# A change to a kernel

A Trainium2 kernel in raw Bass. Each change is traced through the code before it is run; then its result is given, and at the end why.

## The inputs

From the reference program:

~~~python
kernel_name = 'mk_adaln_ffn_d2_seqx_r8_230b3b'
~~~

The reference program's inputs, by name, type and shape:

~~~text
x: float32 [8, 256, 128]
itok_B_0_2: int32 [8]
itok_B_0_8: int32 [8]
L0_cond_W1: float32 [128, 32]
L0_cond_b1: float32 [32]
L0_cond_v: float32 [32]
L0_ffn_gate_weight: float32 [8, 128]
L0_ffn_w1: float32 [8, 512, 128]
L0_ffn_b1: float32 [8, 512]
L0_ffn_w2: float32 [8, 128, 512]
L0_ffn_b2: float32 [8, 128]
L1_cond_W1: float32 [10, 128, 32]
L1_cond_b1: float32 [10, 32]
L1_cond_W2: float32 [10, 32, 128]
L1_cond_b2: float32 [10, 128]
L1_cond_gamma: float32 [10, 128]
L1_cond_beta: float32 [10, 128]
L1_ffn_gate_w: float32 [128, 8]
L1_ffn_w1: float32 [8, 128, 512]
L1_ffn_b1: float32 [8, 512]
L1_ffn_w2: float32 [8, 512, 128]
L1_ffn_b2: float32 [8, 128]
L1_ffn_gamma: float32 [128]
L1_ffn_beta: float32 [128]
~~~

## The kernel

This version passes the check below. Parts that the changes do not touch are left out, as marked.

~~~python
import numpy as np
import concourse.bass as bass
from concourse import mybir
from contextlib import ExitStack
F32 = mybir.dt.float32
F32R = mybir.dt.float32r
BF16 = mybir.dt.bfloat16
F16 = mybir.dt.float16
I32 = mybir.dt.int32
U32 = mybir.dt.uint32
ACT = mybir.ActivationFunctionType
ALU = mybir.AluOpType
AX = mybir.AxisListType
B, S, D, E, H, A = 8, 256, 128, 8, 512, 32
N = B * S
NT = N // 128
# ... lines 17 to 19 left out
BIG = 1.0e30
EPS = 1e-5
GA = 3
TA = GA * 4
# ... lines 24 to 29 stand in the diff
XP = 256.0
NR = 8
FULL = [(0, 2), (0,)]
AT = {
# ... lines 34 to 75 left out
    "yo": 1.3,
# ... lines 77 to 79 left out
    "weigh": 5.0,
    "moe": 2.2,
}
LAG = 3
NH = 4
NTMP = 3
# ... lines 86 to 92 stand in the diff
    "rank": 12.8, "e": 13.0, "w": 16.6, "x2T": 12.9, "x2a": 13.2, "cT": 20.5, "scatter": 2.0,
}
LATE = {
    "h": 1.5, "act_h": 1.5, "xa": 3.3, "stats": 3.6, "rstd": 4.4, "s1": 5.5, "s2": 7.0, "stats2": 8.5, "rstd2": 9.4,
    "n2": 11.2, "nT": 13.5, "xn": 12.9, "nb": 15.35, "hi": 14.6, "lo": 15.8, "lg": 15.3, "d": 14.5, "top": 14.7,
# ... lines 98 to 100 left out
def step_order():
    out = []
    for p in range(2):
        out += [(0, e, g, e) for g in range(GA) for e in (2 * p, 2 * p + 1)]
# ... lines 105 to 113 left out
def build_adaln_ffn(nc, t, out):
    STEPS = step_order()
    NS0 = 32
    US = 4 * NS0
    UD = US + 2 * NTL
    UNITS = [("dense", s, c) for s in range(NS0) for c in range(4)]
# ... lines 120 to 126 left out
    RES = [("dense", s) for s in range(NS0)] + [("tile", i) for i in range(NTL)] + [("dense", s) for s in range(NS0, NS0 + E)]
    res_of = {x: q for q, x in enumerate(RES)}
    def last_unit(q):
        kind, v = RES[q]
        return unit0(v) + 3 if kind == "dense" else US + 2 * v + 1
    with ExitStack() as ctx:
        def sb(name, shape, dt=F32):
            return ctx.enter_context(nc.sbuf_tensor(name, shape, dt))
        def sem(name):
            return ctx.enter_context(nc.semaphore(name))
        scr = [nc.dram_tensor(f"gates{i}", [NT, E, 128], F32, kind="Internal").ap() for i in range(2)]
# ... lines 138 to 174 left out
        gw1 = sb("gw1", [D, E])
# ... lines 176 to 190 left out
        xh = sb("xh", [128, 2, N // 2], F16)
        xl = sb("xl", [128, 2, N // 2], F16)
# ... lines 193 to 195 left out
        ml = hr[:, B * 128 + S:B * 128 + 2 * S]
        xbh = sb("xbh", [128, 512], F16)
        xbl = sb("xbl", [128, 512], F16)
# ... lines 199 to 207 stand in the diff
        OB = sb("OB", [128, TA, E], BF16)
# ... lines 209 to 221 stand in the diff
        tef = sb("tef", [128, 2, NTL])
# ... lines 223 to 229 stand in the diff
        mo = sb("mo", [128, 2, D])
        whl = sb("whl", [128, 2 * E * 512], F16)
        wh = whl[:, 0:E * 512].rearrange("p (e n) -> p e n", e=E)
        wl = whl[:, E * 512:2 * E * 512].rearrange("p (e n) -> p e n", e=E)
        w2 = sb("w2", [128, E, 512])
        w2s = w2[:, :, :].rearrange("p e n -> p (e n)").bitcast(F16).rearrange("p (e n) -> p e n", e=E)
        yg = whl[:, :].bitcast(F32)[:, 0:2 * TA * D].rearrange("p (k d) -> p k d", d=D)
# ... lines 237 to 241 left out
        fgc = sb("fgc", [D, 2])
# ... lines 243 to 259 left out
        iota8 = sb("iota8", [128, 4, E])
# ... lines 261 to 263 left out
        bank = [ctx.enter_context(nc.psum_tensor(f"bank{i}", [128, 512], F32)) for i in range(8)]
        ld = {}
# ... lines 266 to 273 left out
        s_m2 = sem("s_m2")
# ... lines 275 to 282 left out
        s_w16h = sem("s_w16h")
        s_w16 = sem("s_w16")
        s_w2b = [sem(f"s_w2b{e}") for e in range(E)]
# ... lines 286 to 302 stand in the diff
        t_b2 = sem("t_b2")
        s_ab = sem("s_ab")
        s_raw = [sem(f"s_raw{i}") for i in range(2)]
# ... lines 306 to 308 left out
        s_gtb = [sem(f"s_gtb{i}") for i in range(GA)]
# ... lines 310 to 368 left out
        def at(q, pos, fn):
            Q[q].append((pos, len(Q[q]), fn))
        def spread(q, who, pos, step, parts):
# ... lines 372 to 382 left out
        def is_split(u):
            kind, v, c = UNITS[u]
# ... lines 385 to 390 left out
        def slot_free(eng, u):
            if nsp[u] > NH:
                eng.wait_ge(s_m2, split_units[nsp[u] - 1 - NH] + 1)
# ... lines 394 to 403 left out
        nha = np.cumsum(HIA).tolist()
        nhd = np.cumsum([s and not x for s, x in zip(SPLIT, HIA)]).tolist()
        def after(name, g):
            return PLACE[g].get(name, AT.get(name))
        terms = []
        kept = sorted(range(ND), key=lambda s: (STEPS[s][2], s))
        for s in range(NS0 + E):
            if s >= ND:
                terms.append((unit0(s) + 4 + LAG + AT["term"], "y", s))
            else:
# ... lines 414 to 420 stand in the diff
        for g in range(GA):
            terms.append((WP[4 * g + 3] + AT["moe"] + 0.8, "moe", g))
        terms.sort(key=lambda x: x[0])
# ... lines 424 to 429 left out
        def group_of(kind, v):
            return STEPS[v][2] if kind == "y" else v
# ... lines 432 to 462 left out
        def tpos(i):
            return max(US - 0.4 + 0.05 * i, US + 2 * i - 5 + AT["tile"])
# ... lines 465 to 469 left out
        misc.sort(key=lambda x: x[0])
        HOLD = {"xa": 4.5, "nb": 1.6, "moe": 7.5, "bis": 1.8, "rk": 2.0}
        mb, held = {}, [(-1e9, None), (-1e9 + 1, None)]
# ... lines 473 to 483 left out
        def tile_number(eng, name, i):
            if (name, "ready") not in regs:
                eng.wait_ge(t_te, 1)
# ... lines 487 to 497 left out
        def pe_m1(u):
            kind, v, c = UNITS[u]
            o = bank[u % 4]
            def fn(pe):
                if kind == "tile":
# ... lines 503 to 505 left out
                    if c == 0:
                        pe.wait_ge(t_xl, v + 1)
# ... lines 508 to 540 left out
        def result_read(eng, q):
            kind, v = RES[q]
            if kind == "tile":
                eng.wait_ge(t_yo, v + 1)
# ... lines 545 to 548 left out
        def pe_m2(u):
            kind, v, c = UNITS[u]
            q = res_of[(kind, v)]
            o = bank[4 + q % 2]
            def fn(pe):
# ... lines 554 to 561 left out
                if kind == "tile":
# ... lines 563 to 573 left out
                    last.then_inc(s_m2, 1)
# ... lines 575 to 578 left out
                if layer == 1 and e == 0 and c == 0:
                    pe.wait_ge(s_w2f, E)
                if not SPLIT[u]:
                    j = FULL[layer].index(c)
                    pe.matmul(o[:, :], w2[:, e, j * 128:j * 128 + 128], h32[:, nfull[u] % NH, :], start=(c == 0), stop=(c == 3))\
                        .then_inc(s_m2, 1)
# ... lines 585 to 595 left out
                pe.matmul(o[:, :], w_h, b_, start=False, stop=(c == 3)).then_inc(s_m2, 1)
            return fn
        def act_gelu(u):
            kind, v, c = UNITS[u]
            def fn(act):
# ... lines 601 to 603 left out
                if not SPLIT[u] and nfull[u] >= NH:
                    act.wait_ge(s_m2, full_units[nfull[u] - NH] + 1)
                if kind == "tile":
                    for k in range(2):
                        last = act.activation(bank[u % 4][:, k * TS:k * TS + TS], bank[u % 4][:, k * TS:k * TS + TS],
                                              ACT.Gelu, bias=b1f[1][:, 2 * c + k:2 * c + k + 4 * (E - 1) + 1][:, bass.ds(r, 1)],
                                              scale=1.0 / (WS * XS))
# ... lines 611 to 614 left out
                act.activation(o, bank[u % 4][:, :],
                               ACT.Gelu if layer else ACT.Gelu_apprx_tanh,
                               bias=b1f[layer][:, e * 4 + c:e * 4 + c + 1],
                               scale=1.0 / (WS * XS) if layer else 1.0 / (WS * XP)).then_inc(s_g, 1)
            return fn
        def hi_part(q, u):
            def fn(eng):
                eng.wait_ge(s_g, u + 1)
                slot_free(eng, u)
                dst = h16[:, slot(u), :]
                if q == "act":
                    eng.activation(dst, bank[u % 4][:, :], ACT.Copy, scale=HS).then_inc(s_hia, 1)
                else:
                    eng.tensor_scalar(dst, bank[u % 4][:, :], HS, None, ALU.mult).then_inc(s_hid, 1)
            return fn
        def lo_part(u):
            def fn(dve):
                if HIA[u]:
                    dve.wait_ge(s_hia, nha[u])
                else:
                    dve.wait_ge(s_hid, nhd[u])
                slot_free(dve, u)
                dve.scalar_tensor_tensor(l16[:, slot(u), :], bank[u % 4][:, :], HS, h16[:, slot(u), :],
                                         ALU.mult, ALU.subtract).then_inc(s_lo, 1)
# ... lines 639 to 653 left out
        def keep(s):
            def fn(act):
                act.wait_ge(s_m2, 4 * s + 4)
                act.activation(ysv[:, s, :], bank[4 + s % 2][:, :], ACT.Copy).then_inc(s_ysv, 1)
# ... lines 658 to 660 left out
        def gated(i, v):
            def fn(dve):
# ... lines 663 to 670 left out
                else:
                    q = res_of[("dense", v)]
                    dve.wait_ge(s_m2, last_unit(q) + 1)
# ... lines 674 to 678 left out
        def copied(i, kind, v):
            def fn(act):
                if i >= NTMP:
                    act.wait_ge(s_acc, i - NTMP + 1)
                act.wait_ge(m_x2T, v + 1)
                act.activation(tmp[:, i % NTMP, :], bank[mb[("x2T", v)][0]][:, :], ACT.Copy).then_inc(s_tma, 1)
            return fn
        def add(i, kind, v):
            g = group_of(kind, v)
            def fn(eng):
# ... lines 689 to 694 left out
                eng.tensor_tensor(a, a, tmp[:, i % NTMP, :], ALU.add).then_inc(s_acc, 1)
            return fn
        def add_moe(i, g):
            def fn(dve):
                dve.wait_ge(t_moe, 4 * g + 4)
                dve.wait_ge(s_ab, g + 1)
                dve.wait_ge(s_acc, i)
                a = acc[:, g * 512:g * 512 + 512]
                dve.tensor_tensor(a, a, bank[mb[("moe", g)][0]][:, :], ALU.add).then_inc(s_acc, 1)
            return fn
        def add_b2(g):
            def fn(dve):
                dve.wait_ge(t_b2, g + 1)
                dve.wait_ge(s_acc, max(done0[g], where[("x2", g)] + 1))
                a = acc[:, g * 512:g * 512 + 512]
                dve.tensor_tensor(a, a, bank[mb[("b2", g)][0]][:, :], ALU.add).then_inc(s_ab, 1)
# ... lines 711 to 713 left out
        for i, (pos, kind, v) in enumerate(terms):
# ... lines 715 to 725 left out
        def load_gates(j):
# ... lines 727 to 729 left out
            def fn(sp):
# ... lines 731 to 737 left out
                sp.dma_start(Gs[:, j % NGS, :].rearrange("q (t p) -> q t p", t=4),
                             src.to_broadcast([128, 4, 128])).then_inc(s_G[j % NGS], 16)
# ... lines 740 to 749 left out
        def w_free(k):
            return -50.0 + 2 * k if k < 4 else -20.0 + 6.0 * (k - 4)
# ... lines 752 to 765 left out
            def fn(sp):
                if k >= 2:
                    raw_read(sp, k - 2)
                src = t["w_0"][:, k, :] if k < NL else t["w_1"][:, ORDER16[k - NL], :]
                sp.dma_start(wraw[:, k % 2, :], src).then_inc(s_raw[k % 2], 16)
            return fn
        def scale_w(k):
            def fn(eng):
                eng.wait_ge(s_raw[k % 2], loaded(k))
                raw = wraw[:, k % 2, :]
                if k == 0:
                    eng.activation(raw, raw, ACT.Copy, scale=WS).then_inc(s_ws, 1)
                else:
                    eng.tensor_scalar(raw, raw, WS, None, ALU.mult).then_inc(s_ws, 1)
# ... lines 780 to 783 left out
        def high_w(k):
            raw = wraw[:, k % 2, :]
            w2r, w2h, _ = w2_parts(k)
            def by_act(act):
                act.wait_ge(s_ws, k + 1)
                act.activation(wh[:, k, :], raw[:, 0:512], ACT.Copy)
                act.activation(w2h, w2r, ACT.Copy).then_inc(s_wh, 1)
# ... lines 791 to 795 left out
        def low_w(k):
            raw = wraw[:, k % 2, :]
            w2r, w2h, w2l = w2_parts(k)
            def fn(pool):
                pool.wait_ge(s_wh, k + 1)
                pool.tensor_tensor(wl[:, k, :], raw[:, 0:512], wh[:, k, :], ALU.subtract).then_inc(s_w, 1)
                if NF:
                    pool.tensor_scalar(w2[:, k, 0:NF * 128], raw[:, 512:512 + NF * 128], HS, None, ALU.mult)
                pool.tensor_tensor(w2l, w2r, w2h, ALU.subtract).then_inc(s_wv, 1)
            return fn
        last_kept = max(where[("y", s)] for s in range(ND))
        def w16_high(k):
            e = ORDER16[k - NL]
            def fn(act):
                act.wait_ge(s_raw[k % 2], loaded(k))
                act.wait_ge(*in_tmp(last_kept))
                act.activation(w16[:, e * 2048:e * 2048 + 1024], wraw[:, k % 2, :], ACT.Copy, scale=WS).then_inc(s_w16h, 1)
            return fn
        def w16_low(k):
            e = ORDER16[k - NL]
            def fn(dve):
                dve.wait_ge(s_w16h, k - NL + 1)
                dve.scalar_tensor_tensor(w16[:, e * 2048 + 1024:e * 2048 + 2048], wraw[:, k % 2, :], WS,
                                         w16[:, e * 2048:e * 2048 + 1024], ALU.mult, ALU.subtract).then_inc(s_w16, 1)
            return fn
        for k in range(NL + E):
            if k < NL:
                at("act" if k == 0 else "pool", EX[0] - 0.5 if k == 0 else w_free(k) + 0.1, scale_w(k))
                at("act" if k == 0 else "pool", EX[0] - 0.4 if k == 0 else w_free(k) + 0.2, high_w(k))
                at("pool", w_free(k) + 0.3, low_w(k))
            else:
                at("act", w_pos(k) + AT["w16h"], w16_high(k))
                at("dve", w_pos(k) + AT["w16l"], w16_low(k))
            if k:
                at("sp", -60.0 + k if k < 2 else w_pos(k - 2) + AT["raw"], load_w(k))
        def load_w2b(e):
            def fn(sp):
                if e == 0:
                    sp.wait_ge(s_m2, US)
# ... lines 835 to 847 stand in the diff
            load_sem(f"x{g}")
        load_sem("mask")
        def load_x(eng, g):
# ... lines 851 to 859 left out
        def pool_loads(pool):
            pool.wait_ge(t_zm, 1)
# ... lines 862 to 871 left out
            act.dma_start(identb[:, :], t["identb"]).then_inc(ld["identb"], 16)
            act.dma_start(gw0[:, :], t["gw0"]).then_inc(ld["g0"], 16)
            act.dma_start(b1f[0][:, :], t["b1_0"]).then_inc(ld["g0"], 16)
# ... lines 875 to 881 stand in the diff
                sp.dma_start(b2T[i][:, :], t[f"b2T_{i}"]).then_inc(ld["bias"], 16)
            sp.dma_start(b2f[:, :], t["b2_1"]).then_inc(ld["bias"], 16)
            sp.dma_start(b1f[1][:, :], t["b1_1"]).then_inc(ld["bias"], 16)
            sp.dma_start(gw1[:, :], t["gw1"]).then_inc(ld["gw1"], 16)
            sp.dma_start(fgc[:, :], t["fgc"]).then_inc(ld["fgc"], 16)
# ... lines 887 to 901 stand in the diff
                    sp.wait_ge(m_one, 3)
                r = sp.value_load(lid[0:1, b:b + 1], min_val=0, max_val=LANGS - 1)
                sp.dma_start(cw1[:, b, :], t["cw1"][bass.ds(r, 1), :, :].rearrange("a p c -> p (a c)")).then_inc(ld["lang"], 16)
                sp.dma_start(cb1[:, b:b + 1], t["cb1"][bass.ds(r, 1), :].rearrange("a p -> p a")).then_inc(ld["lang"], 16)
                sp.dma_start(cw2[0:A + 1, b, :], t["cw2"][bass.ds(r, 1), :, :].rearrange("a p c -> p (a c)"))\
                    .then_inc(ld["lang"], 16)
            return fn
        def sp_scales(sp):
            sp.wait_ge(p_no, B)
            for b in range(B):
                r = sp.value_load(lid[0:1, b:b + 1], min_val=0, max_val=LANGS - 1)
                sp.dma_start(gbc[:, b, :], t["gbc"][bass.ds(r, 1), :].to_broadcast([128, 2 * D])).then_inc(ld["lang"], 16)
        def behind(k):
# ... lines 915 to 921 stand in the diff
        EB = [0, 1, 2, 3, 4, 5, 4, 5]
        kinds = {}
        def mask_kind(eng, name, b):
# ... lines 925 to 929 left out
            return bass.ds(kinds[name][b], 1)
# ... lines 931 to 989 left out
            def fn(pe):
                o = misc_bank(pe, ("pt", b))
                pe.wait_ge(p_no, b + 1)
                for j in range(2):
                    last = pe.transpose(o[:, j * 128:j * 128 + 128], ptm[:, b % 2, j * 128:j * 128 + 128], ident[:, :])
                last.then_inc(p_tr, 1)
# ... lines 996 to 1007 left out
        def evac(b):
            def fn(act):
                act.wait_ge(p_tr, b + 1)
                if b >= 2:
                    act.wait_ge(p_lg, b - 1)
                    act.wait_ge(p_x, b - 1)
                act.activation(pT[:, b % 2, :], bank[mb[("pt", b)][0]][:, 0:256], ACT.Copy).then_inc(p_ev, 1)
# ... lines 1015 to 1031 left out
        def xsplit(b):
            def fn(dve):
                dve.wait_ge(p_ev, b + 1)
                o_h = xh[:, b // 4, (b % 4) * S:(b % 4) * S + S]
                o_l = xl[:, b // 4, (b % 4) * S:(b % 4) * S + S]
                src = bank[mb[("pt", b)][0]][:, 0:256]
                link(dve, "dve", dve.tensor_scalar(o_h, src, XP, None, ALU.mult))
                dve.scalar_tensor_tensor(o_l, src, XP, o_h, ALU.mult, ALU.subtract).then_inc(p_x, 1)
            return fn
        def logcopy(b):
            def fn(dve):
                dve.wait_ge(p_lg, b + 1)
                dve.tensor_copy(L32[:, 2 * b * E:2 * b * E + 2 * E], bank[mb[("pl", b)][0]][:, 0:2 * E]).then_inc(p_lc, 1)
# ... lines 1045 to 1055 left out
        def act_prologue(act):
# ... lines 1057 to 1060 left out
            act.activation(attn, bank[0][:, :], ACT.Tanh, bias=b1c[:, :]).then_inc(p_th, 1)
            act.wait_ge(p_off, 1)
            act.wait_ge(p_sc, 2)
            act.activation(rows, bank[6][0:B, 0:S], ACT.Copy).then_inc(p_row, 1)
            act.activation(cl[:, :], bank[6][0:B, 0:S], ACT.Identity, bias=off_t[:, 2:3]).then_inc(p_row, 1)
        def act_exponent(i):
            def fn(act):
# ... lines 1068 to 1070 left out
                for l in range(2):
                    act.activation(ET(i)[:, l * S:l * S + S], bank[EB[i]][:, l * S:l * S + S], ACT.Exp,
                                   bias=scol[:, l * B + i:l * B + i + 1], scale=-1.0).then_inc(p_ex, 1)
# ... lines 1074 to 1081 left out
        def dve_prologue(dve):
# ... lines 1083 to 1087 left out
            dve.tensor_scalar(vz[:, :], vm[:, :], vc[:, 0:1], None, ALU.mult).then_inc(p_v, 1)
# ... lines 1089 to 1096 left out
            dve.wait_ge(t_zm, 2)
# ... lines 1098 to 1105 left out
            dve.tensor_tensor(ml[0:B, :], mrow, mh[0:B, :].bitcast(F32), ALU.subtract).then_inc(p_m, 1)
# ... lines 1107 to 1128 left out
            def fn(pe):
                o = misc_bank(pe, ("bis", r))
                if r == 0:
                    pe.wait_ge(p_one, 1)
                pe.wait_ge(b_cnt, r + 1)
                n = 3 if r > 1 else 1
                pe.matmul(o[:, 0:n], onesb[:, :], cnt3[:, r % 2, 0:n], start=True, stop=True).then_inc(b_sum, 1)
# ... lines 1136 to 1174 left out
        def gates0_ev(act):
            act.wait_ge(b_gt, 1)
            act.activation(gT0[:, :], bank[mb[("gT0", 0)][0]][:, 0:128], ACT.Copy,
                           scale=1.0 / (WS * HS)).then_inc(b_ev, 1)
# ... lines 1179 to 1184 left out
        def mid(g):
            m = M0[g]
            def pe_h(pe):
                o = misc_bank(pe, ("h", g))
                if g == 0:
                    pe.wait_ge(ld["lang"], 16 * 4 * B)
# ... lines 1191 to 1195 left out
            def act_h(act):
                o = bank[mb[("h", g)][0]]
                act.wait_ge(m_h, g + 1)
                if g == 0:
                    act.wait_ge(ld["lang"], 16 * 4 * B)
# ... lines 1201 to 1203 left out
                for i in range(2):
                    b = 2 * g + i
                    act.activation(hTs[0:A, i * S:i * S + S], o[0:A, i * S:i * S + S], ACT.Relu,
                                   bias=cb1[:, b:b + 1]).then_inc(m_hs, 1)
# ... lines 1208 to 1235 left out
                def fn(pool):
                    pool.wait_ge(ready, g + 1)
                    link(pool, "pool", pool.tensor_scalar(rs[:, k, :], mv[:, k, :, 1], EPS, None, ALU.add))
                    pool.tensor_tensor(rs[:, k, :], rs[:, k, :], mhalf[:, :], ALU.pow).then_inc(done, 1)
                return fn
            def dve_s1(dve):
                o = bank[mb[("xa", g)][0]]
                dve.wait_ge(m_mv, g + 1)
                if g == 0:
                    dve.wait_ge(ld["lang"], 16 * 4 * B)
# ... lines 1246 to 1272 left out
            def dve_z(dve):
# ... lines 1274 to 1276 left out
                    dve.wait_ge(m_nT, g)
                for i in range(4):
                    last = dve.tensor_scalar(n2f[:, i * 128:i * 128 + 128], x2[:, i * 128:i * 128 + 128], mv[:, 1, i, 0:1],
# ... lines 1280 to 1286 stand in the diff
                for i in range(4):
                    last = pe.transpose(o[:, i * 128:i * 128 + 128], xn32[:, i * 128:i * 128 + 128], ident[:, :])
# ... lines 1289 to 1299 stand in the diff
                pe.wait_ge(m_x2, g + 1)
                for i in range(4):
                    last = pe.transpose(o[:, i * 128:i * 128 + 128], x2[:, i * 128:i * 128 + 128], ident[:, :])
# ... lines 1303 to 1309 left out
            def act_xn(act):
                o = bank[mb[("nT", g)][0]]
                if g == 0:
                    act.wait_ge(ld["fgc"], 16)
# ... lines 1314 to 1317 left out
                act.activation(xn32[:, :], o[:, :], ACT.Identity, bias=fgc[:, 1:2], scale=fgc[:, 0:1]).then_inc(m_xn, 1)
            def dve_split(dve):
                dve.wait_ge(m_xn, g + 1)
                link(dve, "dve", dve.tensor_scalar(xbh[:, :], xn32[:, :], XS, None, ALU.mult))
                dve.scalar_tensor_tensor(xbl[:, :], xn32[:, :], XS, xbh[:, :], ALU.mult, ALU.subtract).then_inc(m_sp, 1)
            def pe_lg(pe):
                o = misc_bank(pe, ("lg", g))
                if g == 0:
                    pe.wait_ge(ld["gw1"], 16)
# ... lines 1327 to 1340 left out
            def choice():
# ... lines 1342 to 1345 left out
                def _(dve):
                    dve.wait_ge(m_d, g + 1)
                    if g == 0:
                        dve.wait_ge(ld["iota8"], 16)
# ... lines 1350 to 1355 left out
                def _(dve):
                    dve.tensor_tensor(dd[:, :], mx8[:, :, 1], mx8[:, :, 0], ALU.subtract).then_inc(m_dd, 1)
                    for i in range(4):
                        last = dve.max_index(ix8[:, i, :], mx8[:, i, :], lg[:, i, :])
                    return last
# ... lines 1361 to 1372 left out
                    def _(dve):
                        ins = dve.tensor_tensor(OB[:, sl, :], OH[:, 0, sl, :], OH[:, 1, sl, :], ALU.add)
                        ins.then_inc(m_oh, 1)
                        return ins
# ... lines 1377 to 1381 left out
            def weights():
# ... lines 1383 to 1386 left out
                def _(dve):
                    dve.wait_ge(m_oh, g + 1)
                    dve.wait_ge(m_e, g + 1)
                    return dve.tensor_scalar(c4[:, :, 0], ee[:, :], 1.0, None, ALU.add)
                @part
                def _(dve):
                    return dve.reciprocal(shares(0), c4[:, :, 0])
                @part
                def _(dve):
                    return dve.tensor_tensor(shares(1), ee[:, :], shares(0), ALU.mult)
                @part
                def _(dve):
                    if g:
                        dve.wait_ge(m_cT, g)
                    w = wA[:, sl, :] if g < GA else wk[:, :, :]
                    return dve.tensor_tensor(wo[:, :, :, :], chosen_of(),
                                             w.rearrange("p t k -> p k t").unsqueeze(3).to_broadcast([128, 2, 4, E]), ALU.mult)
                @part
                def _(dve):
                    dve.tensor_tensor(cw[:, :, :], wo[:, 0, :, :], wo[:, 1, :, :], ALU.add).then_inc(m_cw, 1)
# ... lines 1407 to 1411 left out
            def act_cE(act):
# ... lines 1413 to 1415 left out
                act.activation(cwT[:, :], bank[mb[("cT", g)][0]][0:32, 0:128], ACT.Copy,
                               scale=1.0 if g < GA else 1.0 / (WS * HS)).then_inc(m_cE, 1)
# ... lines 1418 to 1446 left out
            spread("dve", "dve", m + after("top", g), 0.15, choice())
            at("pool", m + after("e", g), pool_e)
            spread("dve", "dve", m + after("w", g), 0.15, weights())
# ... lines 1450 to 1452 left out
            if g < GA:
                at("sp", m + after("cT", g) + 3.0, sp_gtb)
        for g in range(NG):
            mid(g)
        def pe_rank(g):
# ... lines 1458 to 1464 stand in the diff
                pe.matmul(o[:, 0:4 * E], onesb[:, :], off16[:, :].unsqueeze(1).to_broadcast([128, 4, E]), start=False, stop=False,
                          skip_group_check=True)
                for j in range(4 * g + 4):
                    f = max(0, j - 4 * g + 1)
                    last = pe.matmul(o[:, f * E:5 * E], onesb[:, :], OB[:, j:j + 1, :].to_broadcast([128, 5 - f, E]),
# ... lines 1470 to 1472 left out
        def rank(g):
# ... lines 1474 to 1478 left out
            def whole(dve):
                dve.tensor_reduce(idx[:, :, sl], oh2[:, :, :, :], AX.X, ALU.max).then_inc(t_ix, 1)
# ... lines 1481 to 1485 left out
        def _(dve):
            dve.wait_ge(t_zm, 3)
            dve.wait_ge(t_rk, GA)
            return dve.tensor_scalar(ci[:, :], bank[mb[("rk", GA - 1)][0]][:, 4 * E:5 * E], float(TS - 1), None, ALU.add)
        @tiles
        def _(dve):
            return dve.tensor_scalar(ci[:, :], ci[:, :], -TS, None, ALU.bitwise_and)
        @tiles
        def _(dve):
            return dve.tensor_copy(e8[:, 0, :], ci[:, :])
        @tiles
        def _(dve):
            dve.tensor_scalar(e8[:, 2, :], e8[:, 0, :], -1.0, float(CAP), ALU.mult, ALU.add)
            return dve.tensor_tensor_scan(e8[:, 1, :], e8[:, 0, :], zer[:, 0:E], 0.0, ALU.add, ALU.add)
        @tiles
        def _(dve):
            return dve.tensor_tensor(cmp_[:, :, :], e8[:, 1:2, :].to_broadcast([128, NTL, E]),
                                     it256[:, :].unsqueeze(2).to_broadcast([128, NTL, E]), ALU.is_le)
        @tiles
        def _(dve):
            dve.tensor_reduce(tef[:, 0, :], cmp_[:, :, :], AX.X, ALU.add)
            return dve.tensor_tensor(cmp2[:, :, :], cmp_[:, :, :], e8[:, 2:3, :].to_broadcast([128, NTL, E]), ALU.mult)
        @tiles
        def _(dve):
            return dve.tensor_reduce(tef[:, 1, :], cmp2[:, :, :], AX.X, ALU.add)
        @tiles
        def _(dve):
            dve.tensor_scalar(tei[:, 0, :], tef[:, 0, :], float(E - 1), 2048.0, ALU.min, ALU.mult)
            dve.tensor_scalar(tei[:, 1, :], tef[:, 0, :], float(E - 1), 4.0, ALU.min, ALU.mult)
            return dve.tensor_tensor(tef[:, 1, :], tef[:, 1, :], it256[:, :], ALU.add)
# ... lines 1516 to 1545 stand in the diff
                    pool.wait_ge(t_ix, g + 1)
# ... lines 1547 to 1554 stand in the diff
            spread("dve", "dve", RK[g] + AT["rankd"], 0.15, rank(g))
# ... lines 1556 to 1562 stand in the diff
                last = dve.tensor_scalar(b2T[i][:, :], b2T[i][:, :], WS * HS, None, ALU.mult)
            link(dve, "dve", last)
        at("dve", 50.3, dve_b2)
        def tile(i):
# ... lines 1567 to 1630 stand in the diff
                dve.scalar_tensor_tensor(mo[:, i % 2, :], yg[:, n, :], wA[:, i, 1:2], mo1[:, i % 2, :],
                                         ALU.mult, ALU.add).then_inc(t_mo, 1)
            return fn
        def moe(i):
            g = i // 4
            def fn(pe):
                o = misc_bank(pe, ("moe", g)) if i % 4 == 0 else bank[mb[("moe", g)][0]]
                pe.wait_ge(t_mo, i + 1)
                pe.transpose(o[:, (i % 4) * 128:(i % 4) * 128 + 128], mo[:, i % 2, :], ident[:, :]).then_inc(t_moe, 1)
            return fn
        def b2_term(g):
            def fn(pe):
                o = misc_bank(pe, ("b2", g))
                pe.wait_ge(s_gtb[g], 16)
                if g == 0:
                    pe.wait_ge(ld["bias"], 64)
                pe.matmul(o[:, :], b2f[:, :], gTb[:, g * 512:g * 512 + 512], start=True, stop=True).then_inc(t_b2, 1)
            return fn
# ... lines 1649 to 1656 stand in the diff
            pool.memset(selr[:, :].bitcast(F32), 0.0).then_inc(t_zm, 1)
            pool.memset(hr[:, B * 128:B * 128 + 2 * S].bitcast(F32), 0.0).then_inc(t_zm, 1)
            pool.memset(zer[:, :], 0.0).then_inc(t_zm, 1)
            pool.wait_ge(t_zm, 3)
# ... lines 1661 to 1665 left out
            pool.memset(base[:, :], float(np.float32(np.e)))
            link(pool, "pool", pool.memset(mhalf[:, :], -0.5))
            pool.wait_ge(ld["ident"], 16)
            pool.tensor_copy(ident16[:, :], ident[:, :]).then_inc(t_zm, 1)
        at("pool", -99, pool_consts)
        at("pool", -98, pool_loads)
        def act_b1(act):
            act.wait_ge(ld["bias"], 64)
        at("act", 100, act_b1)
        def store(g):
            def fn(sp):
                sp.wait_ge(s_acc, done1[g])
                sp.dma_start(out[:, g * 512:g * 512 + 512], acc[:, g * 512:g * 512 + 512]).then_inc(s_out, 16)
# ... lines 1679 to 1688 left out
        def _(eng):
            for _, _, fn in Q["sp"]:
                fn(eng)
        @block.tensor
        def _(eng):
            for _, _, fn in Q["pe"]:
                fn(eng)
        @block.scalar
        def _(eng):
            for _, _, fn in Q["act"]:
                fn(eng)
        @block.vector
        def _(eng):
            for _, _, fn in Q["dve"]:
                fn(eng)
        @block.gpsimd
        def _(eng):
            for _, _, fn in Q["pool"]:
                fn(eng)
def constants():
# ... lines 1709 to 1712 left out
    allowed = np.stack([l <= j, l >= j, l != j])
    mask = np.where(allowed, 0.0, BIG).astype(np.float32)
    cnt = allowed.sum(axis=1).astype(np.float32)
    maskt = np.zeros((3, 128, 514), np.float32)
# ... lines 1717 to 1719 left out
    sel = np.zeros((B, B, 128), np.float32)
    for b in range(B):
        sel[b, b, :] = 1.0
    vm = np.zeros((NG, A, 2, B), np.float32)
# ... lines 1724 to 1729 stand in the diff
        bits[r] = [k << (30 - 2 * r) for k in (1, 2, 3)]
    return {
        "maskt": bf(maskt),
        "sel": sel.reshape(B, B * 128),
        "vm": vm.reshape(128, 2 * B),
        "ident": np.eye(128, dtype=np.float32),
        "identb": bf(np.eye(128)),
        "bitc": np.broadcast_to(bits.reshape(1, 48).astype(np.int32), (128, 48)).copy(),
# ... lines 1738 to 1744 stand in the diff
    import concourse.bacc as bacc
    from concourse.bass_utils import run_bass_kernel_spmd
    i = {k: np.asarray(v) for k, v in inputs.items()}
    c = np.ascontiguousarray
    x = i["x"].reshape(N, D)
    order = list(FULL[0]) + [k for k in range(4) if k not in FULL[0]]
    a = {
        "xT": c(x.T),
        "xtm": c(x.reshape(NT, 128, D).transpose(1, 0, 2)),
        "ids": c(np.concatenate([i["itok_B_0_2"], i["itok_B_0_8"]])),
# ... lines 1755 to 1776 left out
    a["cst"] = c(np.concatenate([np.tile(i["L0_cond_b1"], NG).reshape(NG * A, 1), np.tile(i["L0_cond_v"], NG).reshape(NG * A, 1), vm],
                                axis=1))
# ... lines 1779 to 1790 left out
~~~

## The check

Each version is built for the chip and then run in the instruction-level simulator with its race detector on. The run must end, and the outputs must be finite and agree with the reference within bounds. A version can fail by a data race, a semaphore race, a deadlock, NaN or inf, wrong values, a read of memory that it has not written, or a refusal by the build. The simulator fills memory that was never written with NaN and refuses most reads of bytes that still belong to an earlier tile.

## Change 1, to the kernel above

~~~diff
--- before.py
+++ after.py
@@ -24,6 +24,7 @@
 ZC = 7
 TS = 256
 NTL = GA * 512 * 2 // TS + E - 1
+RW = 2 * D + 2
 NZ = (E * GA * 512 + TS) // (128 * ZC)
 CAP = GA * 512
 WS, XS, HS = 64.0, 16.0, 8.0
@@ -86,7 +87,8 @@
 NGS = 6
 ND = 12
 NX = 3
-NY = 3
+NXR = 4
+NY = 5
 MID = {
     "h": 1.6, "act_h": 1.5, "xa": 3.1, "stats": 3.6, "rstd": 4.4, "s1": 4.6, "s2": 5.6, "stats2": 6.7, "rstd2": 7.6,
     "n2": 8.9, "nT": 10.3, "xn": 10.0, "nb": 11.65, "hi": 11.3, "lo": 12.6, "lg": 11.6, "d": 11.2, "top": 11.4,
@@ -199,9 +201,12 @@
         ident16 = sb("ident16", [128, 128], F16)
         h16 = sb("h16", [128, NH, 512], F16)
         l16 = sb("l16", [128, NH, 512], F16)
-        scx = nc.dram_tensor("sorted_in", [E * CAP + TS, 2 * D], F16, kind="Internal").ap()
-        scy = nc.dram_tensor("sorted_out", [NTL * TS, D], F32, kind="Internal").ap()
-        xs = sb("xs", [128, TA, 2 * D], F16)
+        scx = nc.dram_tensor("sorted_in", [E * CAP + TS, RW], F16, kind="Internal").ap()
+        scy = nc.dram_tensor("sorted_out", [2 * N + NTL * TS, D], F32, kind="Internal").ap()
+        xs32 = sb("xs", [128, 2 * 8 * RW // 2])
+        xs = xs32[:, :].bitcast(F16).rearrange("p (r k t d) -> p r k t d", r=2, k=2, t=4)
+        xsd = xs32[:, :].bitcast(I32).rearrange("p (r k t d) -> p r k t d", r=2, k=2, t=4)
+        dstc = sb("dstc", [128, 8 * GA + ZC + 2 * NTL], I32)
         n2f = sb("n2f", [128, 4 * D])
         off16 = sb("off16", [128, E], BF16)
         OH = sb("OH", [128, 2, TA, E])
@@ -209,13 +214,11 @@
         wA = sb("wA", [128, TA, 2])
         triu = sb("triu", [128, 128], BF16)
         oh2 = sb("oh2", [128, 2, 4, E])
-        region = sb("region", [128, E])
-        zer = sb("zer", [128, ZC * D])
+        zer = sb("zer", [128, ZC * RW // 2])
         e8 = sb("e8", [128, 4, E])
         ci = sb("ci", [128, E], I32)
         idx = sb("idx", [128, 2, TA], U32)
-        pk2 = sb("pk2", [128, 2, TA])
-        idx2 = sb("idx2", [128, 2, TA], U32)
+        ixy = sb("ixy", [128, NTL * 2], I32)
         it256 = sb("it256", [128, NTL])
         cmp_ = sb("cmp_", [128, NTL, E])
         cmp2 = sb("cmp2", [128, NTL, E])
@@ -223,7 +226,8 @@
         tei = sb("tei", [128, 3, NTL], I32)
         wraw = sb("wraw", [128, 2, 1024])
         wr = wraw[:, :, :].rearrange("p a n -> p (a n)")
-        xr = wr.bitcast(F16)[:, 0:NX * 512].rearrange("p (k z d) -> p k z d", k=NX, z=2)
+        xr = wr.bitcast(F16)[:, 0:NXR * 2 * RW].rearrange("p (k z d) -> p k z d", k=NXR, z=2)
+        xrd = wr.bitcast(I32)[:, 0:NXR * RW].rearrange("p (k z d) -> p k z d", k=NXR, z=2)[:, :, :, D:D + 1]
         xt = sb("xt", [128, NX, 2 * TS], F16)
         yo = sb("yo", [128, NY, 2 * D])
         mo1 = sb("mo1", [128, 2, D])
@@ -286,17 +290,17 @@
         s_w2f = sem("s_w2f")
         t_rk = sem("t_rk")
         t_ix = sem("t_ix")
-        t_pl = sem("t_pl")
+        t_zd = sem("t_zd")
         t_te = sem("t_te")
         t_z = sem("t_z")
         t_zm = sem("t_zm")
-        t_sc = sem("t_sc")
-        t_xr = [sem(f"t_xr{i}") for i in range(NX)]
+        t_sc = [sem(f"t_sc{g}") for g in range(GA)]
+        t_xr = [sem(f"t_xr{i}") for i in range(NXR)]
         t_tr = sem("t_tr")
         t_xl = sem("t_xl")
         t_yo = sem("t_yo")
         t_ys = [sem(f"t_ys{i}") for i in range(NY)]
-        t_yg = [sem(f"t_yg{i}") for i in range(TA)]
+        t_yg = [sem(f"t_yg{g}") for g in range(GA)]
         t_mo1 = sem("t_mo1")
         t_mo = sem("t_mo")
         t_moe = sem("t_moe")
@@ -414,7 +418,7 @@
                 terms.append((4 * ND + AT["kept0"] + KEPT * kept.index(s), "y", s))
         M0 = [4.0 * max(s for s in range(NS0) if STEPS[s][2] == g) + 10 for g in range(NG)]
         MO = UD + 4.0
-        WP = [MO + AT["weigh"] + 1.7 * i for i in range(TA)]
+        WP = [MO + AT["weigh"] + 1.0 + 1.6 * i for i in range(TA)]
         BP = [US - 0.46, US - 0.44, US + 5.1]
         for g in range(NG):
             terms.append((M0[g] + after("x2a", g), "x2", g))
@@ -835,13 +839,13 @@
                 sp.dma_start(w2[:, e, 0:128], t["w_1"][:, e, 512:640]).then_inc(s_w2b[e], 16)
             return fn
         def scale_w2b(e):
-            def fn(pool):
-                pool.wait_ge(s_w2b[e], 16)
-                pool.tensor_scalar(w2[:, e, 0:128], w2[:, e, 0:128], WS * HS, None, ALU.mult).then_inc(s_w2f, 1)
+            def fn(act):
+                act.wait_ge(s_w2b[e], 16)
+                act.activation(w2[:, e, 0:128], w2[:, e, 0:128], ACT.Copy, scale=WS * HS).then_inc(s_w2f, 1)
             return fn
         for e in range(E):
             at("sp", US + 8.2 + 2.0 * e, load_w2b(e))
-            at("pool", US + 14.2 + 2.0 * e, scale_w2b(e))
+            at("act", US + 14.3 + 2.0 * e, scale_w2b(e))
         for name in ("c0", "c1", "ids", "xtm", "bitc", "ident", "ty", "sel", "identb", "g0"):
             load_sem(name)
         for g in range(NG):
@@ -875,7 +879,7 @@
         at("sp", -100, sp_loads)
         at("sp", -57.5, sp_loads2)
         at("act", -101, act_loads)
-        for name in ("bias", "gw1", "fgc", "iota8", "sort", "lang"):
+        for name in ("bias", "gw1", "fgc", "iota8", "sort", "lang", "dst"):
             load_sem(name)
         def sp_consts(sp):
             for i in range(2):
@@ -887,15 +891,21 @@
             sp.dma_start(iota8[:, :, :], t["iota8"]).then_inc(ld["iota8"], 16)
             sp.dma_start(triu[:, :], t["triu"]).then_inc(ld["sort"], 16)
             sp.dma_start(it256[:, :], t["it256"]).then_inc(ld["sort"], 16)
-            sp.dma_start(region[:, :], t["region"]).then_inc(ld["sort"], 16)
+            sp.dma_start(dstc[:, :], t["dstc"]).then_inc(ld["dst"], 16)
             sp.dma_start(off16[:, :], t["off16"]).then_inc(ld["sort"], 16)
         zr = scx.rearrange("(n p c) d -> n p (c d)", p=128, c=ZC)
         def sp_zero(i):
             def fn(sp):
                 if i == 0:
-                    sp.wait_ge(t_zm, 3)
+                    sp.wait_ge(t_zd, 1)
                 sp.dma_start(zr[i, :, :], zer[:, :].bitcast(F16)).then_inc(t_z, 16)
             return fn
+        def pool_spare(pool):
+            pool.wait_ge(ld["dst"], 16)
+            pool.wait_ge(t_zm, 3)
+            pool.tensor_copy(zer[:, :].bitcast(I32).rearrange("p (c d) -> p c d", c=ZC)[:, :, D:D + 1],
+                             dstc[:, 8 * GA:8 * GA + ZC].unsqueeze(2)).then_inc(t_zd, 1)
+        at("pool", w_free(3) + 0.35, pool_spare)
         def sp_lang(b):
             def fn(sp):
                 if b == 0:
@@ -915,7 +925,7 @@
             return w_pos(k - 2) + AT["raw"] + 0.1
         at("sp", behind(2), sp_consts)
         for i in range(NZ):
-            at("sp", behind(3 + i // 5) + 0.1 * (i % 5), sp_zero(i))
+            at("sp", behind(5 + i // 5) + 0.1 * (i % 5), sp_zero(i))
         for b in range(B):
             at("sp", behind(6 + b // 4) + 0.1 * (b % 4), sp_lang(b))
         at("sp", 14, sp_scales)
@@ -1280,7 +1290,7 @@
                                              rs[:, 1, i:i + 1], ALU.subtract, ALU.mult)
                 last.then_inc(m_n2, 1)
             def rows_of(k):
-                return xs[:, 4 * g:4 * g + 4, k * D:k * D + D]
+                return xs[:, g % 2, :, :, k * D:k * D + D]
             def pe_nb(pe):
                 o = misc_bank(pe, ("nb", g))
                 pe.wait_ge(m_xn, g + 1)
@@ -1289,11 +1299,16 @@
                 last.then_inc(m_nb, 1)
             def act_rows(act):
                 act.wait_ge(m_nb, g + 1)
-                o = bank[mb[("nb", g)][0]][:, :].rearrange("p (t d) -> p t d", t=4)
+                if g >= 2:
+                    act.wait_ge(t_sc[g - 2], 16 * 8)
+                o = bank[mb[("nb", g)][0]][:, :].rearrange("p (t d) -> p t d", t=4).unsqueeze(1).to_broadcast([128, 2, 4, D])
                 act.activation(rows_of(0), o, ACT.Copy, scale=XS).then_inc(m_xh, 1)
             def dve_rows(dve):
+                if g == 0:
+                    dve.wait_ge(ld["dst"], 16)
                 dve.wait_ge(m_xh, g + 1)
-                o = bank[mb[("nb", g)][0]][:, :].rearrange("p (t d) -> p t d", t=4)
+                dve.tensor_copy(xsd[:, g % 2, :, :, D:D + 1], dstc[:, 8 * g:8 * g + 8].rearrange("p (k t) -> p k t", k=2).unsqueeze(3))
+                o = bank[mb[("nb", g)][0]][:, :].rearrange("p (t d) -> p t d", t=4).unsqueeze(1).to_broadcast([128, 2, 4, D])
                 dve.scalar_tensor_tensor(rows_of(1), o, XS, rows_of(0), ALU.mult, ALU.subtract).then_inc(m_xs, 1)
             def pe_x2T(pe):
                 o = misc_bank(pe, ("x2T", g))
@@ -1458,7 +1473,7 @@
             def fn(pe):
                 o = misc_bank(pe, ("rk", g))
                 pe.wait_ge(m_oh, g + 1)
-                pe.wait_ge(ld["sort"], 64)
+                pe.wait_ge(ld["sort"], 48)
                 sl = slice(4 * g, 4 * g + 4)
                 pe.matmul(o[:, 0:4 * E], triu[:, :], OB[:, sl, :].rearrange("p t e -> p (t e)"), start=True, stop=False,
                           skip_group_check=True)
@@ -1516,30 +1531,6 @@
         @tiles
         def _(dve):
             dve.tensor_scalar(tei[:, 2, :], tef[:, 1, :], float(E * CAP), None, ALU.min).then_inc(t_te, 1)
-        place_parts = []
-        def places(fn):
-            place_parts.append(fn)
-        @places
-        def _(dve):
-            dve.wait_ge(t_te, 1)
-            return dve.tensor_tensor(e8[:, 3, :], e8[:, 1, :], e8[:, 0, :], ALU.subtract)
-        @places
-        def _(dve):
-            return dve.tensor_tensor(e8[:, 3, :], e8[:, 3, :], region[:, :], ALU.subtract)
-        @places
-        def _(dve):
-            for k in range(2):
-                last = dve.tensor_tensor(OH[:, k, :, :], OH[:, k, :, :], e8[:, 3:4, :].to_broadcast([128, TA, E]), ALU.mult)
-            return last
-        @places
-        def _(dve):
-            return dve.tensor_reduce(pk2[:, :, :], OH[:, :, :, :], AX.X, ALU.add)
-        @places
-        def _(dve):
-            return dve.tensor_tensor(pk2[:, :, :], pk2[:, :, :], idx[:, :, :], ALU.add)
-        @places
-        def _(dve):
-            dve.tensor_copy(idx2[:, :, :], pk2[:, :, :]).then_inc(t_pl, 1)
         def scatter(g, i, k):
             def fn(pool):
                 if i == 4 * g and k == 0:
@@ -1547,8 +1538,8 @@
                     pool.wait_ge(m_xs, g + 1)
                     if g == 0:
                         pool.wait_ge(t_z, 16 * NZ)
-                pool.indirect_dma_start(scx, bass.IndirectOffsetOnAxis(idx[:, k, i:i + 1], 0), xs[:, i, :], None)\
-                    .then_inc(t_sc, 16)
+                pool.indirect_dma_start(scx, bass.IndirectOffsetOnAxis(idx[:, k, i:i + 1], 0), xs[:, g % 2, k, i % 4, :], None)\
+                    .then_inc(t_sc[g], 16)
             return fn
         for g in range(GA):
             at("pe", mpos[("rk", g)], pe_rank(g))
@@ -1556,7 +1547,6 @@
             for n in range(8):
                 at("pool", RK[g] + after("scatter", g) + (0.9 * n if g < GA - 1 else 0.01 * n), scatter(g, 4 * g + n // 2, n % 2))
         spread("dve", "dve", RK[GA - 1] + 1.75, 0.15, tile_parts)
-        spread("dve", "dve", US + 12.3, 0.4, place_parts)
         def dve_b2(dve):
             dve.wait_ge(ld["bias"], 64)
             for i in range(2):
@@ -1567,64 +1557,72 @@
             p = tpos(i)
             def sp_in(sp):
                 if i == 0:
-                    sp.wait_ge(t_sc, 16 * 2 * TA)
+                    for g in range(GA):
+                        sp.wait_ge(t_sc[g], 16 * 8)
                     sp.wait_ge(s_w, E)
                     sp.wait_ge(s_w16, E)
-                if i >= NX:
-                    sp.wait_ge(t_tr, i - NX + 1)
+                if i >= NXR:
+                    sp.wait_ge(t_xl, i - NXR + 1)
                 r = tile_number(sp, "sp", i)
-                sp.dma_start(xr[:, i % NX, :, :], scx[bass.ds(r, TS), :].rearrange("(z p) d -> p z d", p=128))\
-                    .then_inc(t_xr[i % NX], 16)
+                sp.dma_start(xr[:, i % NXR, :, :], scx[bass.ds(r, TS), :].rearrange("(z p) d -> p z d", p=128))\
+                    .then_inc(t_xr[i % NXR], 16)
             def pe_t(pe):
                 o = misc_bank(pe, ("t", i))[:, :].bitcast(F16)
                 if i == 0:
                     pe.wait_ge(t_zm, 4)
-                pe.wait_ge(t_xr[i % NX], 16 * (i // NX + 1))
+                pe.wait_ge(t_xr[i % NXR], 16 * (i // NXR + 1))
                 for k in range(2):
                     for z in range(2):
                         c = k * TS + z * 128
-                        last = pe.transpose(o[:, c:c + 128], xr[:, i % NX, z, k * D:k * D + D], ident16[:, :])
+                        last = pe.transpose(o[:, c:c + 128], xr[:, i % NXR, z, k * D:k * D + D], ident16[:, :])
                 last.then_inc(t_tr, 1)
             def evac_x(eng):
                 if i >= NX:
                     eng.wait_ge(s_m1, US + 2 * (i - NX) + 2)
+                own = 8 * GA + ZC + 2 * i
+                eng.wait_ge(t_xr[i % NXR], 16 * (i // NXR + 1))
+                eng.tensor_tensor(ixy[:, 2 * i:2 * i + 2].unsqueeze(2), xrd[:, i % NXR, :, :], dstc[:, own:own + 2].unsqueeze(2), ALU.min)
                 eng.wait_ge(t_tr, i + 1)
                 o = bank[mb[("t", i)][0]][:, :].bitcast(F16)
                 eng.tensor_copy(xt[:, i % NX, :], o[:, 0:2 * TS]).then_inc(t_xl, 1)
             def dve_y(dve):
                 if i >= NY:
-                    dve.wait_ge(t_ys[i % NY], 16 * (i // NY))
+                    dve.wait_ge(t_ys[i % NY], 32 * (i // NY))
                 dve.wait_ge(s_m2, US + 2 * i + 2)
                 dve.tensor_scalar(yo[:, i % NY, :], bank[4 + res_of[("tile", i)] % 2][:, 0:2 * D], 1.0 / (WS * HS), None,
                                   ALU.mult).then_inc(t_yo, 1)
-            def sp_out(sp):
-                sp.wait_ge(t_yo, i + 1)
-                sp.dma_start(scy[i * TS:i * TS + TS, :].rearrange("(z p) d -> p z d", p=128),
-                             yo[:, i % NY, :].rearrange("p (z d) -> p z d", z=2)).then_inc(t_ys[i % NY], 16)
-            at("sp", p - 1 if i < NX else tpos(i - NX) + 0.5, sp_in)
+            def to_tokens(z):
+                def fn(pool):
+                    pool.wait_ge(t_yo, i + 1)
+                    pool.indirect_dma_start(scy, bass.IndirectOffsetOnAxis(ixy[:, 2 * i + z:2 * i + z + 1].bitcast(U32), 0),
+                                            yo[:, i % NY, z * D:z * D + D], None).then_inc(t_ys[i % NY], 16)
+                return fn
+            at("sp", p - 1 if i < NXR else tpos(i - NXR) + 0.5, sp_in)
             at("pe", mpos[("t", i)], pe_t)
             at("dve", p + AT["tdve"], evac_x)
             at("dve", US + 2 * i + 1 + LAG + AT["yo"], dve_y)
-            at("sp", US + 2 * i + 1 + LAG + 1.7, sp_out)
+            for z in range(2):
+                at("pool", US + 2 * i + 1 + LAG + 1.6 + 0.8 * z, to_tokens(z))
         for i in range(NTL):
             tile(i)
-        def gather(i, k):
-            n = 2 * i + k
-            def fn(pool):
-                if n == 0:
-                    for z in range(NY):
-                        pool.wait_ge(t_ys[z], 16 * ((NTL + NY - 1 - z) // NY))
-                    pool.wait_ge(t_pl, 1)
-                    pool.wait_ge(s_m2, US)
-                pool.indirect_dma_start(yg[:, n, :], None, scy, bass.IndirectOffsetOnAxis(idx2[:, k, i:i + 1], 0))\
-                    .then_inc(t_yg[i], 16)
-            return fn
+        def collect(g):
+            def fn(sp):
+                if g == 0:
+                    sp.wait_ge(s_m2, US)
+                    for y in range(NY):
+                        sp.wait_ge(t_ys[y], 32 * ((NTL + NY - 1 - y) // NY))
+                sp.dma_start(yg[:, 8 * g:8 * g + 8, :].rearrange("p (t k) d -> p t (k d)", t=4),
+                             scy[1024 * g:1024 * g + 1024, :].rearrange("(t p k) d -> p t (k d)", t=4, p=128)).then_inc(t_yg[g], 16)
+            return fn
+        for g in range(GA):
+            at("sp", UD + LAG + 2.4 + 0.1 * g, collect(g))
         def weigh(i):
             def fn(dve):
                 n = 2 * i
                 if i >= 2:
                     dve.wait_ge(t_moe, i - 1)
-                dve.wait_ge(t_yg[i], 32)
+                if i % 4 == 0:
+                    dve.wait_ge(t_yg[i // 4], 16)
                 dve.tensor_scalar(mo1[:, i % 2, :], yg[:, n, :], wA[:, i, 0:1], None, ALU.mult).then_inc(t_mo1, 1)
                 dve.wait_ge(t_mo1, i + 1)
                 n += 1
@@ -1649,8 +1647,6 @@
         for g in range(GA):
             at("pe", mpos[("b2", g)], b2_term(g))
         for i in range(TA):
-            at("pool", MO + 1.6 * i, gather(i, 0))
-            at("pool", MO + 1.6 * i + 0.8, gather(i, 1))
             at("dve", WP[i], weigh(i))
             at("pe", WP[i] + AT["moe"], moe(i))
         def pool_consts(pool):
@@ -1724,6 +1720,11 @@
     for g in range(NG):
         for p in range(2):
             vm[g, :, p, 2 * g + p] = 1.0
+    p = np.arange(128)[:, None, None]
+    dst = [((4 * g + np.arange(4)[None, None, :]) * 128 + p) * 2 + np.arange(2)[None, :, None] for g in range(GA)]
+    dst.append(np.full((128, ZC), 1 << 20))
+    dst.append(2 * N + p * 2 * NTL + np.arange(2 * NTL)[None, None, :])
+    dstc = np.concatenate([x.reshape(128, -1) for x in dst], axis=1).astype(np.int32)
     bits = np.zeros((16, 3), np.int64)
     bits[0] = [1 << 30, 0, 0]
     for r in range(1, 16):
@@ -1738,7 +1739,7 @@
         "iota8": np.broadcast_to(np.arange(E, dtype=np.float32), (128, 4, E)).copy(),
         "triu": bf(np.triu(np.ones((128, 128)), 1)),
         "off16": bf(np.broadcast_to(CAP // 128 * np.arange(E, dtype=np.float32), (128, E))),
-        "region": np.broadcast_to(CAP * np.arange(E, dtype=np.float32), (128, E)).copy(),
+        "dstc": dstc,
         "it256": np.broadcast_to(TS * np.arange(NTL, dtype=np.float32), (128, NTL)).copy(),
     }
 def kernel(**inputs):
~~~

### Trace

1. Hunks in order.
 - `RW = 2*D+2` = 258, `NXR` = 4, `NY` = 5.
 - `scx` is 258 f16 wide; `scy` has 2N + NTL*TS rows. `xs` becomes two group slots with f16 and I32 views; `dstc` is new.
 - `region`, `pk2`, `idx2` go; `ixy` comes; `zer` is 903 words.
 - `xr` has 4 slots plus view `xrd`. `t_pl` becomes `t_zd`; `t_sc` and `t_yg` are per group.
 - `WP` moves. `scale_w2b` goes from Pool to ACT.
 - `ld["dst"]`, `pool_spare`, later `sp_zero`; `rows_of`, `act_rows`, `dve_rows`; the sort wait is 48; `place_parts` is removed.
 - `scatter`, `sp_in`, `pe_t`, `evac_x`, `dve_y` change. `sp_out` becomes `to_tokens`, `gather` becomes `collect`, `weigh` changes its wait. `constants` swaps `region` for `dstc`.

2. Shapes. TA = 12, NTL = 3*512*2/256 + 7 = 19, CAP = 1536. `scx` has 8*1536 + 256 = 12544 rows = 14*896, so NZ = 14 fits `(n p c)` with c = 7. `zer` is 7*258/2 = 903 words, bitcast to 1806 f16 = 7*258. `xs` is 2*8*258/2 = 2064 words, 4128 f16 = 2*2*4*258; the I32 view has d = 129, and its element 128 is f16 columns 256-257, past both halves. `xrd` is 4*258 = 1032 words = 4*2*129. All agree.

3. `dstc` columns: 3*8 + 7 + 38 = 69, equal to `8*GA + ZC + 2*NTL`. The group entry is ((4g+t)*128+p)*2+k with k major, and `dve_rows` splits it `(k t)`. The loop variable `p` is reused in `constants`, but only `bits` follows, which loops over `r`. Input `t["dstc"]` is declared in left-out lines; `bitc` is int32 in the same dictionary.

4. Do the first stale bytes of `zer` reach `scx`? `pool_spare` waits `ld["dst"]` 16 and `t_zm` 3, writes column 128 of each 129-word row, and raises `t_zd`; `sp_zero(0)` waits `t_zd`. The scan reads `zer[:, 0:E]`, words 0-7, disjoint from the new ints. 1<<20 converts exactly in fp32, as the Trainium skill's vector page puts integer exactness below 2^24. As f16 halves, the stored integers are at most 0x0BFF, so none is a NaN pattern.

5. Can `pool_spare` stall the build-up? It sits at w_free(3)+0.35, behind `low_w(3)`, which needs raw load 3. The `dst` DMA is in `sp_consts` at w_pos(0)+raw+0.1, while `load_w(3)` is at w_pos(1)+raw. With an increasing `w_pos` (left out) SP has issued it earlier. `sp_zero(0)` at w_pos(3)+raw+0.1 waits only on Pool work already reachable. No cycle appears.

6. Sort count: `triu`, `it256`, `off16` give 48, and `pe_rank` waits 48. No printed wait asks for 64.

7. `xs` reuse. g = 0 and 1 take slots 0 and 1; g = 2 returns to slot 0. `act_rows(2)` waits `t_sc[0]` at 16*8, which eight scatters give. `dve_rows(2)` waits `m_xh` 3, so its integer copy also follows that wait. `scatter(g,...)` waits `m_xs`, raised after the integer copy on the same FIFO engine. Could this new ACT wait close a cycle? `scatter(0)` needs rank 0, `m_xs` 1 and the zeros, none from group 2. RK and the M0 gaps rest on left-out lines; nothing printed points backwards.

8. Operand legality. `rows_of` is [128,2,4,128], three free dims as written, with a step-0 PSUM input. Each instruction has a single PSUM input. `xsd[..., D:D+1]` and `dstc...unsqueeze(3)` are both [128,2,4,1].

9. `xr` now covers words 0-1031 of `wraw`, so slot 3 enters the second half (1024 up), which was outside it before. Is a weight there still being read? `sp_in(0)` waits `s_w16` at E: all eight `w16_low` are done, each after its `w16_high`. Loads 9, 11, 13, 15 used that half and are all consumed. That closes it.

10. `xr` reuse: i = 4 waits `t_xl` 1. `evac_x(0)` runs the min read, then waits `t_tr` 1, then copies with the increment, so both the transposes and the min are over. The receive wait for i = 4 is 16*2 on `t_xr[0]`; for i = 18, slot 2, 16*5, with loads 2, 6, 10, 14, 18. Depending on `AT["tile"]`, load 4 may be queued before load 3; it waits only on tile 0, so nothing hangs.

11. Destinations. Does a padding row hit a live row? It holds 1<<20, and the min with 4096 + p*38 + 2i+z gives the spare; the highest is 4096 + 4826 + 37 = 8959, and `scy` has 8960 rows. Spare rows are distinct for each p, i, z. A real row holds at most 3071 and wins the min. Unused tiles start at E*CAP and read the 256 zeroed rows. Every token has two choices in different regions, so rows 0-3071 are each written once and duplicates do not arise.

12. `ixy` has no semaphore of its own. Pool waits `t_yo` i+1, raised by `dve_y(i)` at US+2i+5.3, behind `evac_x(i)` on the Vector queue. The skill's PSUM page states that VectorE's queue is strict FIFO, and the completion increment is attached to the later instruction. Each tile has its own two columns, so no later write meets the read.

13. `yo`: `dve_y(5)` waits `t_ys[0]` 32, two DMAs of 16. The two share a semaphore, but only the full total is waited on, and the next pair is issued after it. Final counts for y = 0..4: 4,4,4,4,3 tiles, (23-y)//5 gives 4,4,4,4,3. `collect(0)` waits for all of them.

14. `collect`: row 1024g + 256t + 2p + k goes to `yg[:, 8g+2t+k]`, and `weigh` reads n = 2i and 2i+1 with i = 4g+t: the same place. `yg` aliases `whl`; the `s_m2` US wait is kept. `weigh` waits `t_yg[i//4]` 16 at i = 0, 4, 8, first reads in their groups. The removed `t_pl` wait guarded only `idx2`, also gone.

15. `scale_w2b` on ACT: an in-place fp32 Copy in SBUF times 512, legal, after `s_w2b[e]`; PE still waits `s_w2f` E. Its DMA is at US+8.2+2e, earlier than ACT's US+14.3+2e. SP entries before it wait on earlier tile copies. `collect` at UD+5.4 lies past the last Pool write at US+42.4 = UD+4.4, and after all `load_w2b`.

16. Space: `yo` +2048, `xs` +2112, `dstc` +276, `ixy` +152, `zer` +28, removals -224, about +4392 bytes. The total cannot be formed because allocations are left out.

17. Weighing: no printed line leaves an unordered access or a short count. The riskiest new access is Pool's read of `ixy`, closed by `pool.wait_ge(t_yo, i + 1)` behind the Vector FIFO; the growth over `wraw` is closed by `s_w16` at E. What remains is queue positions in left-out lines and space. The forecast is a pass.

Verdict before the run: it passes the check (chance of passing: 83 in 100).

### Result

The version passed the check. It also gave the right result on a Trainium2 chip.

## Why change 1 passed

A near version failed with a semaphore race:

~~~text
SemaphoreRace: Activation (I-5942) waits for semaphore $131 t_sc >= 128, which can be met by Pool (I-8548) (incremented it to 16), Pool (I-8551) (incremented it to 32), Pool (I-8558) (incremented it to 48), Pool (I-8561) (incremented it to 64), Pool (I-8564) (incremented it to 80), Pool (I-8574) (incremented it to 96), Pool (I-8577) (incremented it to 112), Pool (I-8580) (incremented it to 128) and also by Pool (I-8595) (incremented it to 144), Pool (I-8598) (incremented it to 160), Pool (I-8601) (incremented it to 176), Pool (I-8604) (incremented it to 192), Pool (I-8607) (incremented it to 208), Pool (I-8613) (incremented it to 224), Pool (I-8616) (incremented it to 240), Pool (I-8623) (in [cut]
~~~

From that version to this one:

~~~diff
--- before.py
+++ after.py
@@ -295,5 +295,5 @@
         t_z = sem("t_z")
         t_zm = sem("t_zm")
-        t_sc = sem("t_sc")
+        t_sc = [sem(f"t_sc{g}") for g in range(GA)]
         t_xr = [sem(f"t_xr{i}") for i in range(NXR)]
         t_tr = sem("t_tr")
@@ -1301,5 +1301,5 @@
                 act.wait_ge(m_nb, g + 1)
                 if g >= 2:
-                    act.wait_ge(t_sc, 16 * 8 * (g - 1))
+                    act.wait_ge(t_sc[g - 2], 16 * 8)
                 o = bank[mb[("nb", g)][0]][:, :].rearrange("p (t d) -> p t d", t=4).unsqueeze(1).to_broadcast([128, 2, 4, D])
                 act.activation(rows_of(0), o, ACT.Copy, scale=XS).then_inc(m_xh, 1)
@@ -1540,5 +1540,5 @@
                         pool.wait_ge(t_z, 16 * NZ)
                 pool.indirect_dma_start(scx, bass.IndirectOffsetOnAxis(idx[:, k, i:i + 1], 0), xs[:, g % 2, k, i % 4, :], None)\
-                    .then_inc(t_sc, 16)
+                    .then_inc(t_sc[g], 16)
             return fn
         for g in range(GA):
@@ -1558,5 +1558,6 @@
             def sp_in(sp):
                 if i == 0:
-                    sp.wait_ge(t_sc, 16 * 2 * TA)
+                    for g in range(GA):
+                        sp.wait_ge(t_sc[g], 16 * 8)
                     sp.wait_ge(s_w, E)
                     sp.wait_ge(s_w16, E)
~~~

The riskiest place is the cut of `xs` to two group slots: group 2's rows go into `xs[:, g % 2, ...]`, slot 0, which group 0's scatters read. `act_rows` for g = 2 does `act.wait_ge(t_sc[g - 2], 16 * 8)`. Only the eight `scatter(0, ...)` DMAs increment `t_sc[0]`, and 8 × 16 = 128 is their full total, so the wait proves that all eight are complete. `dve_rows` then waits for `m_xh`, so the second half and the index column follow too.

The near version had one `t_sc` and waited for `16 * 8 * (g - 1)`, which is 128 at g = 2. The message lists eight Pool increments from 16 to 128 and then further ones from 144 up. By the code, the further ones likely begin with group 1's scatters, which nothing holds back until ACT has passed or until group 0's increments have arrived. The rule reported is the message's: increments beyond those intended can meet the wait, which is a race when they are ordered neither after the wait nor after the increments it counted. The Trainium skill's DMA page gives the physical reason: DMAs in flight that share a semaphore can fill the count with early engine completions before an older one has landed. An early pass would let group 2 overwrite rows still being scattered; that harm on a chip was not run. `sp_in` waited for the grand total 384 and now waits for each of three totals of 128.

The trace in hindsight. Step 7 decided it: it tied the reuse of slot 0 to `t_sc[0]` at 16*8 and to eight scatters, without saying why a single shared count would fail.

Step 4 is false in "the stored integers are at most 0x0BFF": `zer` holds 1 << 20, or 0x100000. Its f16 halves are 0x0000 and 0x0010, so the claim of no NaN pattern stands.

Steps 5, 7 and 10 leaned on left-out queue positions, step 9 on a left-out `NL`, and step 16 on left-out allocations. The pass settles that the build fits and that no deadlock arises. Step 12's queue order also used an unprinted position, but `dve_y` waits for the tile's `s_m2`, which needs the `xt` copy behind the write of `ixy`.

To carry over. When a buffer filled per group is cut to fewer slots and the reuse waits on DMA completions, check that the awaited semaphore receives only the DMAs of the group being retired, up to their full total, unless later groups' increments are ordered after the wait or after the increments it counts.
